# A change to a kernel

A Trainium2 kernel in Tile for eight cores. Each change is traced through the code before it is run; then its result is given, and at the end why.

## The inputs

From the reference program:

~~~python
kernel_name = 'mk_adaln_d1_jaxref_r4_d3448b'
~~~

The reference program's inputs, by name, type and shape, before any split over the cores:

~~~text
L0_attn_x: bfloat16 [2, 4096, 256]
L0_attn_f_in_proj: bfloat16 [1024, 256]
L0_attn_f_conv_w: bfloat16 [512, 1, 4]
L0_attn_f_conv_b: bfloat16 [512]
L0_attn_f_x_proj: bfloat16 [96, 512]
L0_attn_f_dt_w: bfloat16 [512, 64]
L0_attn_f_dt_b: bfloat16 [512]
L0_attn_f_A_log: bfloat16 [512, 16]
L0_attn_f_D: bfloat16 [512]
L0_attn_f_out_proj: bfloat16 [256, 512]
L0_attn_b_in_proj: bfloat16 [1024, 256]
L0_attn_b_conv_w: bfloat16 [512, 1, 4]
L0_attn_b_conv_b: bfloat16 [512]
L0_attn_b_x_proj: bfloat16 [96, 512]
L0_attn_b_dt_w: bfloat16 [512, 64]
L0_attn_b_dt_b: bfloat16 [512]
L0_attn_b_A_log: bfloat16 [512, 16]
L0_attn_b_D: bfloat16 [512]
L0_attn_b_out_proj: bfloat16 [256, 512]
L0_attn_ln_g: bfloat16 [256]
L0_attn_ln_b: bfloat16 [256]
L0_ffn_w1_w: bfloat16 [1024, 256]
L0_ffn_w1_s: bfloat16 [1024]
L0_ffn_w2_w: bfloat16 [1024, 256]
L0_ffn_w2_s: bfloat16 [1024]
L0_ffn_h1_w: bfloat16 [1024, 1024]
L0_ffn_h1_s: bfloat16 [1024]
L0_ffn_h2_w: bfloat16 [1024, 1024]
L0_ffn_h2_s: bfloat16 [1024]
L0_ffn_w3_w: bfloat16 [256, 1024]
L0_ffn_w3_s: bfloat16 [256]
L0_c: bfloat16 [2, 256]
L0_wmod: bfloat16 [256, 1536]
~~~

## The kernel

This version passes the check below.

~~~python
from concourse import mybir
import concourse.bass as bass
from concourse.kernels.custom_comms.mesh import tile_mesh_allgather_device, tile_mesh_alltoall_device
F = mybir.dt.float32
BF = mybir.dt.bfloat16
ACT = mybir.ActivationFunctionType
ALU = mybir.AluOpType
ALLC = ("core_a", "core_b", "hbm")
GROUPS = [list(range(8))]
EPS = 1e-5
NCH = 8
T = 512
def input_shard_spec():
    s = {
        "L0_attn_x": ("core_a", None, None),
        "L0_c": ("core_a", None),
        "L0_ffn_w3_w": (None, ALLC),
    }
    for n in ("w1", "w2", "h1", "h2"):
        s[f"L0_ffn_{n}_w"] = (ALLC, None)
        s[f"L0_ffn_{n}_s"] = (ALLC,)
    return s
def kernel(tc, ins, outs):
    nc = tc.nc
    V, S, G, PE, SP = nc.vector, nc.scalar, nc.gpsimd, nc.tensor, nc.sync
    ins = {k: v[(slice(None),) * len(v.shape)] for k, v in ins.items()}
    out = outs[0]
    x_in = ins["L0_attn_x"][0].rearrange("(n p) m -> n p m", p=128)
    pid_sp = SP.partition_id()
    dir_sp = (pid_sp // 2) % 2
    half_sp = pid_sp % 2
    k_sp = pid_sp % 4
    pid_v = V.partition_id()
    dir_v = (pid_v // 2) % 2
    pid_a = S.partition_id()
    dir_a = (pid_a // 2) % 2
    base_a = (pid_a // 4) * 4
    from contextlib import ExitStack
    es = ExitStack()
    with es:
        pool = lambda name, bufs, **k: es.enter_context(tc.tile_pool(name=name, bufs=bufs, **k))
        cst = pool("cst", 1)
        dram = pool("dram", 1, space=bass.MemoryType.DRAM)
        dramr = pool("dramr", 2, space=bass.MemoryType.DRAM)
        w1 = pool("w1", 1)
        w2 = pool("w2", 2)
        w3 = pool("w3", 3)
        wa = pool("wa", 4)
        psd = pool("psd", 2, space=bass.MemoryType.PSUM)
        psy = pool("psy", 1, space=bass.MemoryType.PSUM)
        psg = pool("psg", 2, space=bass.MemoryType.PSUM)
        def gbank(name="pg"):
            return psg.tile([128, 512], F, name=name, tag="pg")
        xin = {}
        def load_x(c):
            xt = w2.tile([128, 4, 256], BF, name="xt")
            for k in range(4):
                ti = 4 * c + k
                SP.dma_start(out=xt[:, k, :], in_=x_in[bass.ds(dir_sp * (31 - 2 * ti) + ti, 1)].rearrange("n p m -> (n p) m"))
            xin[c] = xt
        load_x(0)
        def staged(name, shape):
            d = dram.tile([2] + shape, BF, name=f"st_{name}")
            for i, p in enumerate(("f", "b")):
                (SP if i == 0 else S).dma_start(out=d[i], in_=ins[f"L0_attn_{p}_{name}"])
            return d
        st_ip = staged("in_proj", [1024, 256])
        st_cw = staged("conv_w", [512, 1, 4])
        st_cb = staged("conv_b", [512])
        st_xp = staged("x_proj", [96, 512])
        st_dw = staged("dt_w", [512, 64])
        st_db = staged("dt_b", [512])
        st_al = staged("A_log", [512, 16])
        st_D = staged("D", [512])
        st_op = staged("out_proj", [256, 512])
        cT = cst.tile([128, 2], BF, name="cT")
        SP.dma_start(out=cT[:], in_=ins["L0_c"].rearrange("o (b p) -> p (o b)", p=128))
        wmod = cst.tile([128, 2, 1536], BF, name="wmod")
        S.dma_start(out=wmod[:], in_=ins["L0_wmod"].rearrange("(b p) e -> p b e", p=128))
        I = cst.tile([128, 128], BF, name="I")
        IJ = cst.tile([128, 2, 128], BF, name="IJ")
        P = cst.tile([128, 128], BF, name="P")
        mask = cst.tile([128, 32], BF, name="mask")
        G.memset(IJ[:], 1.0)
        G.affine_select(out=IJ[:, 0, :], in_=IJ[:, 0, :], compare_op=ALU.is_equal, fill=0.0, base=0, pattern=[[-1, 128]], channel_multiplier=1)
        G.affine_select(out=IJ[:, 1, :], in_=IJ[:, 1, :], compare_op=ALU.is_equal, fill=0.0, base=-127, pattern=[[1, 128]], channel_multiplier=1)
        V.tensor_copy(I[:], IJ[:, 0, :])
        V.tensor_copy(P[:], IJ[:, bass.ds(dir_v, 1), :].rearrange("p a b -> p (a b)"))
        J = IJ[:, 1, :]
        V.tensor_reduce(out=mask[:], in_=IJ[:, 0, :].rearrange("p (q j) -> p j q", q=4), op=ALU.max, axis=mybir.AxisListType.X)
        ipx = w3.tile([128, 4, 256], BF, name="ipx", tag="h")
        ipz = w3.tile([128, 2, 256], BF, name="ipz", tag="hc")
        ipd = st_ip[bass.ds(dir_sp, 1)].rearrange("a (h p) m -> (a p) h m", p=128)
        own = half_sp * 2
        oth = 2 - half_sp * 2
        SP.dma_start(out=ipx[:, 0:2, :], in_=ipd[:, bass.ds(own, 2), :])
        SP.dma_start(out=ipx[:, 2:4, :], in_=ipd[:, bass.ds(oth, 2), :])
        SP.dma_start(out=ipz[:], in_=ipd[:, bass.ds(own + 4, 2), :])
        cw = cst.tile([128, 4, 4], BF, name="cw")
        cwd = st_cw[bass.ds(dir_sp, 1)].rearrange("a (h p) o k -> (a p) h (o k)", p=128)
        SP.dma_start(out=cw[:, 0:2, :], in_=cwd[:, bass.ds(own, 2), :])
        SP.dma_start(out=cw[:, 2:4, :], in_=cwd[:, bass.ds(oth, 2), :])
        cb = cst.tile([128, 4, 1], BF, name="cb")
        cbd = st_cb[bass.ds(dir_sp, 1)].rearrange("a (h p o) -> (a p) h o", p=128, o=1)
        SP.dma_start(out=cb[:, 0:2, :], in_=cbd[:, bass.ds(own, 2), :])
        SP.dma_start(out=cb[:, 2:4, :], in_=cbd[:, bass.ds(oth, 2), :])
        xp = w3.tile([96, 4, 128], BF, name="xp", tag="hc")
        xpd = st_xp[bass.ds(dir_sp, 1)].rearrange("a r (h c) -> (a r) h c", c=128)
        SP.dma_start(out=xp[:, 0:2, :], in_=xpd[:, bass.ds(own, 2), :])
        SP.dma_start(out=xp[:, 2:4, :], in_=xpd[:, bass.ds(oth, 2), :])
        dw = cst.tile([128, 2, 64], BF, name="dw")
        SP.dma_start(out=dw[:], in_=st_dw[bass.ds(dir_sp, 1)].rearrange("a (h p) r -> (a p) h r", p=128)[:, bass.ds(own, 2), :])
        al = cst.tile([128, 2, 16], BF, name="al")
        SP.dma_start(out=al[:], in_=st_al[bass.ds(dir_sp, 1)].rearrange("a (h p) r -> (a p) h r", p=128)[:, bass.ds(own, 2), :])
        dbD = cst.tile([128, 2, 2, 1], BF, name="dbD")
        for i, d in enumerate((st_db, st_D)):
            SP.dma_start(out=dbD[:, i], in_=d[bass.ds(dir_sp, 1)].rearrange("a (h p o) -> (a p) h o", p=128, o=1)[:, bass.ds(own, 2), :])
        opw = w3.tile([128, 2, 256], BF, name="opw", tag="hc")
        opd = st_op[bass.ds(dir_sp, 1)].rearrange("a (b p) (h c) -> (a p) b h c", p=128, c=256)
        SP.dma_start(out=opw[:].rearrange("p b (o c) -> p b o c", o=1), in_=opd[:, :, bass.ds(half_sp, 1), :])
        csf = cst.tile([128, 2], F, name="csf")
        S.activation(csf[:], cT[:], ACT.Silu)
        csp = cst.tile([128, 3, 2], BF, name="csp")
        r1 = cst.tile([128, 2], F, name="r1")
        r2 = cst.tile([128, 2], F, name="r2")
        V.tensor_copy(csp[:, 0], csf[:])
        V.tensor_sub(r1[:], csf[:], csp[:, 0])
        V.tensor_copy(csp[:, 1], r1[:])
        V.tensor_sub(r2[:], r1[:], csp[:, 1])
        V.tensor_copy(csp[:, 2], r2[:])
        pm = gbank()
        for i, v in enumerate((1, 0, 4, 3)):
            for mb in range(2):
                n = 0
                for part in range(3):
                    for kb in range(2):
                        PE.matmul(pm[:, i * 2 + mb:i * 2 + mb + 1], wmod[:, kb, v * 256 + mb * 128:v * 256 + mb * 128 + 128], csp[:, part, kb:kb + 1], start=(n == 0), stop=(n == 5))
                        n += 1
        modp = cst.tile([128, 4, 2], F, name="modp")
        V.tensor_copy(modp[:].rearrange("p a b -> p (a b)"), pm[:, 0:8])
        V.tensor_scalar_add(modp[:, 0:3:2, :], modp[:, 0:3:2, :], 1.0)
        CA, SA, CB, SB = (lambda mb, i=i: modp[:, i, mb:mb + 1] for i in range(4))
        cwf = cst.tile([128, 16], F, name="cwf")
        V.tensor_copy(cwf[:], cw[:].rearrange("p a b -> p (a b)"))
        cbf = cst.tile([128, 4], F, name="cbf")
        V.tensor_copy(cbf[:], cb[:].rearrange("p a b -> p (a b)"))
        dbDf = cst.tile([128, 2, 2], F, name="dbDf")
        V.tensor_copy(dbDf[:], dbD[:].rearrange("p a b o -> p a (b o)"))
        dg = wa.tile([128, 16, 128], BF, name="dg", tag="a")
        for i in range(16):
            (V if i % 2 == 0 else V).tensor_scalar_mul(dg[:, i, :], I[:], cwf[:, i:i + 1])
        Wt = cst.tile([128, 4, 2, 512], BF, name="Wt")
        for tap in range(4):
            for mb in range(2):
                pw = gbank()
                for g in range(4):
                    PE.matmul(pw[:, g * 128:(g + 1) * 128], ipx[:, g, mb * 128:(mb + 1) * 128], dg[:, g * 4 + tap, :], start=True, stop=True)
                if mb == 0:
                    V.tensor_copy(Wt[:, tap, mb, :], pw[:])
                else:
                    S.copy(Wt[:, tap, mb, :], pw[:])
        Wz = cst.tile([128, 2, 256], BF, name="Wz")
        pw = gbank()
        for mb in range(2):
            for g in range(2):
                PE.matmul(pw[:, mb * 256 + g * 128:mb * 256 + (g + 1) * 128], ipz[:, g, mb * 128:(mb + 1) * 128], I[:], start=True, stop=True)
        V.tensor_copy(Wz[:].rearrange("p a b -> p (a b)"), pw[:])
        xpA = cst.tile([128, 4, 80], BF, name="xpA")
        xpB = cst.tile([128, 4, 16], BF, name="xpB")
        pw = gbank()
        pw4 = pw[:, 0:384].rearrange("p (g c) -> p g c", g=4)
        for g in range(4):
            PE.matmul(pw4[:, g, :], xp[:, g, :], I[0:96, 0:96], start=True, stop=True)
        V.tensor_copy(xpA[:, :, 0:64], pw4[:, :, 0:64])
        V.tensor_copy(xpA[:, :, 64:80], pw4[:, :, 80:96])
        V.tensor_copy(xpB[:], pw4[:, :, 64:80])
        dwT = cst.tile([64, 2, 128], BF, name="dwT")
        pw = gbank()
        for g in range(2):
            PE.matmul(pw[0:64, g * 128:(g + 1) * 128], dw[:, g, :], I[:], start=True, stop=True)
        V.tensor_copy(dwT[:].rearrange("p a b -> p (a b)"), pw[0:64, 0:256])
        opT = cst.tile([128, 2, 256], BF, name="opT")
        pw = gbank()
        for g in range(2):
            for mb in range(2):
                PE.matmul(pw[:, g * 256 + mb * 128:g * 256 + (mb + 1) * 128], opw[:, mb, g * 128:(g + 1) * 128], I[:], start=True, stop=True)
        V.tensor_copy(opT[:].rearrange("p a b -> p (a b)"), pw[:])
        Aneg = cst.tile([128, 32], F, name="Aneg")
        S.activation(Aneg[:], al[:].rearrange("p a b -> p (a b)"), ACT.Exp)
        V.tensor_scalar_mul(Aneg[:], Aneg[:], -1.0)
        dD = cst.tile([128, 2, 128], BF, name="dD")
        for g in range(2):
            V.tensor_scalar_mul(dD[:, g, :], I[:], dbDf[:, 1, g:g + 1])
        nh = cst.tile([128, 4], F, name="nh")
        G.memset(nh[:], -0.5)
        halo = cst.tile([128, 2, 3], BF, name="halo")
        G.memset(halo[:], 0.0)
        hl = cst.tile([128, 2, 16], F, name="hl")
        V.memset(hl[:], 0.0)
        send = cst.tile([128, 8, 256], BF, name="send")
        G.memset(send[:], 0.0)
        wown = cst.tile([128, 22 * 128], BF, name="wown", tag="ev")
        wall = cst.tile([128, 8, 22 * 128], BF, name="wall")
        modb = cst.tile([128, 4, 256], F, name="modb")
        def prep_ffn():
            wn = {}
            for n, cols in (("w1", 256), ("w2", 256), ("h1", 1024), ("h2", 1024)):
                t = (w2 if cols == 1024 else w1).tile([128, cols], BF, name=f"nat_{n}", tag={"w1": "xn2_0", "w2": "xn2_1"}.get(n, "hA"))
                SP.dma_start(out=t[:], in_=ins[f"L0_ffn_{n}_w"])
                s1 = cst.tile([128, 1], BF, name=f"s_{n}")
                SP.dma_start(out=s1[:], in_=ins[f"L0_ffn_{n}_s"].rearrange("(p o) -> p o", o=1))
                s1f = cst.tile([128, 1], F, name=f"sf_{n}")
                V.tensor_copy(s1f[:], s1[:])
                d = cst.tile([128, 128], BF, name=f"d_{n}")
                V.tensor_scalar_mul(d[:], I[:], s1f[:])
                wn[n] = (t, d)
            t3 = cst.tile([128, 2, 128], BF, name="nat_w3")
            SP.dma_start(out=t3[:], in_=ins["L0_ffn_w3_w"].rearrange("(b p) k -> p b k", p=128))
            s3 = cst.tile([128, 2], BF, name="s_w3")
            SP.dma_start(out=s3[:], in_=ins["L0_ffn_w3_s"].rearrange("(b p) -> p b", p=128))
            s3f = cst.tile([128, 2], F, name="sf_w3")
            V.tensor_copy(s3f[:], s3[:])
            d3 = cst.tile([128, 2, 128], BF, name="d_w3")
            for b in range(2):
                V.tensor_scalar_mul(d3[:, b, :], I[:], s3f[:, b:b + 1])
            blocks = []
            for n, nb in (("w1", 2), ("w2", 2), ("h1", 8), ("h2", 8)):
                t, d = wn[n]
                blocks += [(t[:, k * 128:(k + 1) * 128], d[:]) for k in range(nb)]
            blocks += [(t3[:, b, :], d3[:, b, :]) for b in range(2)]
            yield
            for i0 in range(0, 22, 4):
                bl = blocks[i0:i0 + 4]
                pw = gbank()
                for i, (l, r) in enumerate(bl):
                    PE.matmul(pw[:, i * 128:(i + 1) * 128], l, r, start=True, stop=True)
                yield
                S.copy(wown[:, i0 * 128:(i0 + len(bl)) * 128], pw[:, 0:len(bl) * 128])
            tile_mesh_allgather_device(tc, wall[:], wown[:], "R P F -> S P R F", replica_groups=GROUPS)
            yield
            csb = cst.tile([128, 3, 2, 128], BF, name="csb", tag="recv4")
            V.tensor_copy(csb[:], csp[:].unsqueeze(3).broadcast_to([128, 3, 2, 128]))
            lnt = w2.tile([128, 2, 256], BF, name="lnt", tag="th")
            for i, n in enumerate(("ln_g", "ln_b")):
                SP.dma_start(out=lnt[:, i, :], in_=ins[f"L0_attn_{n}"].rearrange("(o m) -> o m", o=1).broadcast_to([128, 256]))
            def bc(v):
                pw = gbank()
                n = 0
                for part in range(3):
                    for kb in range(2):
                        PE.matmul(pw[:, 0:256], csb[:, part, kb, :], wmod[:, kb, v * 256:(v + 1) * 256], start=(n == 0), stop=(n == 5))
                        n += 1
                return pw
            def gate(pw, dst):
                sg = w1.tile([128, 256], F, name="sg", tag="t2")
                ab = w1.tile([128, 256], F, name="ab", tag="x1_0")
                V.tensor_scalar(sg[:], pw[:, 0:256], 0.0, 2.0, ALU.is_ge, ALU.mult)
                V.tensor_scalar_add(sg[:], sg[:], -1.0)
                V.tensor_mul(ab[:], sg[:], pw[:, 0:256])
                V.scalar_tensor_tensor(dst, ab[:], 0.25, sg[:], ALU.max, ALU.mult)
            ga = w1.tile([128, 256], F, name="ga", tag="d2")
            pw = bc(2)
            yield
            gate(pw, ga[:])
            pw = bc(5)
            yield
            gate(pw, modb[:, 3, :])
            yield
            V.tensor_mul(modb[:, 0, :], ga[:], lnt[:, 0, :])
            pw = bc(1)
            yield
            V.scalar_tensor_tensor(modb[:, 1, :], pw[:, 0:256], 1.0, ga[:], ALU.add, ALU.mult)
            pw = bc(0)
            yield
            V.tensor_add(modb[:, 2, :], pw[:, 0:256], lnt[:, 1, :])
            V.tensor_mul(modb[:, 2, :], modb[:, 2, :], ga[:])
            yield
            for r in range(8):
                G.tensor_mul(wall[:, r, 20 * 128:22 * 128], wall[:, r, 20 * 128:22 * 128], modb[:, 3, :])
                yield
        ch = {}
        def rstd(var_ap, n, eps, name):
            ve = w2.tile([128, 4], F, name="ve_" + name)
            V.tensor_scalar_add(ve[:, 0:n], var_ap, eps)
            rs = w2.tile([128, 4], F, name="rs_" + name)
            G.tensor_tensor(rs[:, 0:n], ve[:, 0:n], nh[:, 0:n], ALU.pow)
            return rs
        def norm(c):
            xt = xin.pop(c)
            st = w2.tile([128, 4, 6], F, name="st")
            mv = w2.tile([128, 4, 2], F, name="mv")
            for k in range(4):
                V.bn_stats(st[:, k, :], xt[:, k, :])
                if k == 1:
                    yield
            for k in range(4):
                V.bn_aggr(mv[:, k, :], st[:, k, :])
            rs = rstd(mv[:, :, 1], 4, EPS, "p")
            yield
            xn = xns[c] = w1.tile([128, 4, 256], BF, name="xn")
            for k in range(4):
                V.tensor_scalar(xn[:, k, :], xt[:, k, :], mv[:, k, 0:1], rs[:, k:k + 1], ALU.subtract, ALU.mult)
            if c + 2 < NCH:
                load_x(c + 2)
            yield
        xns = {}
        def prologue(c):
            d = ch[c] = {}
            xn = xns.pop(c)
            hT = w1.tile([128, 2, 3 + T], BF, name="hT")
            pts = []
            for mb in range(2):
                pt = gbank()
                pts.append(pt)
                for k in range(4):
                    PE.matmul(pt[:, k * 128:(k + 1) * 128], xn[:, k, mb * 128:(mb + 1) * 128], P[:], start=True, stop=True)
            yield
            G.tensor_copy(hT[:, :, 0:3], halo[:])
            for mb in range(2):
                S.activation(hT[:, mb, 3:], pts[mb][:], ACT.Identity, bias=SA(mb), scale=CA(mb))
            G.tensor_copy(halo[:], hT[:, :, T:T + 3])
            xz = w2.tile([128, 6, T], BF, name="xz")
            xi, zs = d["xi"], d["zs"] = xz[:, 0:4, :], xz[:, 4:6, :]
            for g0 in range(0, 4, 2):
                pts = []
                for g in range(g0, g0 + 2):
                    pt = gbank()
                    pts.append(pt)
                    n = 0
                    for tap in range(4):
                        for mb in range(2):
                            PE.matmul(pt[:], Wt[:, tap, mb, g * 128:(g + 1) * 128], hT[:, mb, tap:tap + T], start=(n == 0), stop=(n == 7))
                            n += 1
                yield
                for g in range(g0, g0 + 2):
                    S.activation(xz[:, g, :], pts[g - g0][:], ACT.Identity, bias=cbf[:, g:g + 1])
            yield
            pts = []
            for g in range(2):
                pt = gbank()
                pts.append(pt)
                for mb in range(2):
                    PE.matmul(pt[:], Wz[:, mb, g * 128:(g + 1) * 128], hT[:, mb, 3:3 + T], start=(mb == 0), stop=(mb == 1))
            yield
            for g in range(2):
                S.copy(xz[:, 4 + g, :], pts[g][:])
            xzf = xz[:].rearrange("p a b -> p (a b)")
            S.activation(xzf, xzf, ACT.Silu)
            yield
            pt = gbank()
            for g in range(4):
                PE.matmul(pt[0:80, :], xpA[:, g, :], xi[:, g, :], start=(g == 0), stop=(g == 3))
            pt2 = gbank()
            pb = pt2[:, 0:128].rearrange("p (b s) -> p b s", s=16)
            for b in range(8):
                for par in range(2):
                    for g in range(4):
                        PE.matmul(pb[64 * par:64 * par + 64, b, :], xi[:, g, b::8], xpB[:, g, :], start=(g == 0), stop=(g == 3))
            yield
            dcs = w1.tile([80, T], BF, name="dcs")
            S.copy(dcs[:], pt[0:80, :])
            dc = d["dc"] = dramr.tile([16, T], BF, name="dcd")
            SP.dma_start(out=dc[:], in_=dcs[64:80, :])
            BT = w2.tile([128, 8, 8], BF, name="BT")
            pv = pt2[:, 0:128].rearrange("p (b pp r s) -> p b pp r s", b=8, pp=4, r=2)
            for par in range(2):
                V.tensor_copy(BT[64 * par:64 * par + 64].rearrange("p b (pp s) -> p b pp s", pp=4), pv[64 * par:64 * par + 64, :, :, par, :])
            dgB = d["dgB"] = w2.tile([128, 8, 32, 8], BF, name="dgB")
            G.tensor_mul(dgB[:], mask[:].unsqueeze(1).unsqueeze(3).broadcast_to([128, 8, 32, 8]), BT[:].unsqueeze(2).broadcast_to([128, 8, 32, 8]))
            pts = []
            for g in range(2):
                pt = gbank()
                pts.append(pt)
                PE.matmul(pt[:], dwT[:, g, :], dcs[0:64, :], start=True, stop=True)
            yield
            dt = d["dt"] = w2.tile([128, 2, T], BF, name="dt")
            for g in range(2):
                S.activation(dt[:, g, :], pts[g][:], ACT.Softplus, bias=dbDf[:, 0, g:g + 1])
            u = w1.tile([128, 2, T], BF, name="u")
            for g in range(2):
                V.tensor_mul(u[:, g, :], dt[:, g, :], xi[:, g, :])
            yield
            uT = d["uT"] = w2.tile([128, 2, 8, 128], BF, name="uT")
            for g in range(2):
                pts = []
                for b0 in range(0, 8, 4):
                    pt = gbank()
                    pts.append(pt)
                    for b in range(4):
                        for par in range(2):
                            PE.matmul(pt[64 * par:64 * par + 64, b * 128:(b + 1) * 128], u[:, g, b0 + b::8], I[:], start=True, stop=True)
                yield
                for i, b0 in enumerate((0, 4)):
                    S.copy(uT[:, g, b0:b0 + 4, :].rearrange("p a b -> p (a b)"), pts[i][:])
            yield
        recv = {}
        NP = 16 * NCH
        A_, PD_, H_, HC_, CQ_, YAC_ = {}, {}, {}, {}, {}, {}
        def idx(n):
            return n // 16, (n % 16) // 2, n % 2
        def e_cq(n):
            c, p, g = idx(n)
            t = CQ_[n // 4] = w2.tile([128, 4, T], BF, name="Cq")
            SP.dma_start(out=t[:], in_=ch[c]["dc"][2 * p:2 * p + 4, :].unsqueeze(0).broadcast_to([128, 4, T]))
        def e_exp(n):
            c, p, g = idx(n)
            a = A_[n] = wa.tile([128, 2, T], F, name="a")
            for s in range(2):
                i = g * 16 + 2 * p + s
                S.activation(a[:, s, :], ch[c]["dt"][:, g, :], ACT.Exp, scale=Aneg[:, i:i + 1])
        def e_pd(n):
            c, p, g = idx(n)
            par, pp = p % 2, p // 2
            uT, dgB = ch[c]["uT"], ch[c]["dgB"]
            pd = PD_[n] = psd.tile([128, T, 2], F, name="pd")
            for b in range(8):
                for q in range(2):
                    r = 64 * par + 32 * q
                    PE.matmul(pd[:, q * 256 + b:(q + 1) * 256:8, :], uT[r:r + 32, g, b, :], dgB[r:r + 32, b, :, 2 * pp:2 * pp + 2], start=True, stop=True, skip_group_check=True)
        def e_scan(n):
            c, p, g = idx(n)
            h = H_[n] = w3.tile([128, 2, T], BF, name="h")
            a, pd = A_.pop(n), PD_.pop(n)
            for s in range(2):
                V.tensor_tensor_scan(h[:, s, :], a[:, s, :], pd[:, :, s], hl[:, g, 2 * p + s:2 * p + s + 1], ALU.mult, ALU.add)
        def e_hc(n):
            c, p, g = idx(n)
            h = H_.pop(n)
            hc = HC_[n] = w3.tile([128, 2, T], BF, name="hc")
            G.tensor_mul(hc[:], h[:], CQ_[n // 4][:, 2 * (p % 2):2 * (p % 2) + 2, :])
            if c + 1 < NCH:
                G.tensor_copy(hl[:, g, 2 * p:2 * p + 2], h[:, :, T - 1])
        def e_yac(n):
            c, p, g = idx(n)
            if p == 0:
                YAC_[c, g] = psy.tile([128, T], F, name=f"yac{g}")
                PE.matmul(YAC_[c, g][:], dD[:, g, :], ch[c]["xi"][:, g, :], start=True, stop=False, skip_group_check=True)
            hc = HC_.pop(n)
            for s in range(2):
                PE.matmul(YAC_[c, g][:], I[:], hc[:, s, :], start=False, stop=(p == 7 and s == 1), skip_group_check=True)
        def post(c):
            zs = ch[c]["zs"]
            yg = w1.tile([128, 2, T], BF, name="yg")
            for g in range(2):
                V.tensor_mul(yg[:, g, :], YAC_[c, g][:], zs[:, g, :])
                yield
            snd = send
            pos = []
            for k in range(0, 4, 2):
                po = gbank()
                pos.append(po)
                for kk in range(2):
                    for g in range(2):
                        PE.matmul(po[:, kk * 256:(kk + 1) * 256], yg[:, g, (k + kk) * 128:(k + kk + 1) * 128], opT[:, g, :], start=(g == 0), stop=(g == 1))
            yield
            for k in range(0, 4, 2):
                for kk in range(2):
                    slot = base_a + (k + kk) + dir_a * (3 - 2 * (k + kk))
                    S.copy(snd[:, bass.ds(slot, 1), :].rearrange("p a b -> p (a b)"), pos[k // 2][:, kk * 256:(kk + 1) * 256])
            rv = recv[c] = cst.tile([128, 8, 256], BF, name=f"recv{c}", tag=f"recv{c if c < 5 else 8 - c}")
            tile_mesh_alltoall_device(tc, rv[:], snd[:], replica_groups=GROUPS)
            yield
        def ffn(c):
            js = (c, NCH - 1 - c)
            last = c == NCH - 1
            x1s, xn2s, pfs, xos, ths = [], [], [], [], []
            for ji, j in enumerate(js):
                xo = w2.tile([128, 256], BF, name="xo")
                xos.append(xo)
                SP.dma_start(out=xo[:], in_=x_in[bass.ds(k_sp + 4 * j, 1)].rearrange("n p m -> (n p) m"))
            yield
            for ji, j in enumerate(js):
                pf = gbank()
                pfs.append(pf)
                rf, rb = recv[j], recv[NCH - 1 - j]
                for hh, (r_, M, sl) in enumerate(((rf, I[:], (0, 1, 4, 5)), (rb, J, (2, 3, 6, 7)))):
                    for n, s_ in enumerate(sl):
                        PE.matmul(pf[:, hh * 256:(hh + 1) * 256], M, r_[:, s_, :], start=(n == 0), stop=(n == 3))
            yield
            for ji in range(2):
                th = w2.tile([128, 512], BF, name="th")
                ths.append(th)
                S.activation(th[:], pfs[ji][:], ACT.Tanh, scale=0.5)
            yield
            def mixA(ji):
                xo, th = xos[ji], ths[ji]
                st = w2.tile([128, 2, 6], F, name="st2")
                mv = w2.tile([128, 2, 2], F, name="mv2")
                dd = w2.tile([128, 256], BF, name="dd")
                V.tensor_add(dd[:], th[:, 0:256], th[:, 256:512])
                V.bn_stats(st[:, 0, :], xo[:])
                V.bn_stats(st[:, 1, :], dd[:])
                for i in range(2):
                    V.bn_aggr(mv[:, i, :], st[:, i, :])
                ve = w2.tile([128, 2], F, name="ve2")
                V.tensor_scalar_add(ve[:, 0:1], mv[:, 0, 1:2], EPS)
                V.tensor_scalar_add(ve[:, 1:2], mv[:, 1, 1:2], 16 * EPS)
                rs = w2.tile([128, 2], F, name="rs2")
                G.tensor_tensor(rs[:], ve[:], nh[:, 0:2], ALU.pow)
                t3 = w2.tile([128, 256], BF, name="t3")
                G.tensor_add(t3[:], xo[:], modb[:, 2, :])
                mixd[ji] = (dd, mv, rs, t3)
            def mixB(ji):
                xo = xos[ji]
                dd, mv, rs, t3 = mixd[ji]
                t2 = w1.tile([128, 256], F, name="t2")
                V.scalar_tensor_tensor(t2[:], xo[:], mv[:, 0, 0:1], modb[:, 1, :], ALU.subtract, ALU.mult)
                V.scalar_tensor_tensor(t2[:], t2[:], rs[:, 0:1], t3[:], ALU.mult, ALU.add)
                d2 = w1.tile([128, 256], F, name="d2")
                V.scalar_tensor_tensor(d2[:], dd[:], mv[:, 1, 0:1], modb[:, 0, :], ALU.subtract, ALU.mult)
                x1 = w1.tile([128, 256], F, name="x1", tag=f"x1_{ji}")
                V.scalar_tensor_tensor(x1[:], d2[:], rs[:, 1:2], t2[:], ALU.mult, ALU.add)
                x1s.append(x1)
                st3 = w2.tile([128, 6], F, name="st3")
                mv3 = w2.tile([128, 2], F, name="mv3")
                V.bn_stats(st3[:], x1[:])
                V.bn_aggr(mv3[:], st3[:])
                mixd[ji] = (mv3, rstd(mv3[:, 1:2], 1, EPS, "f"))
            def mixC(ji):
                mv3, rs3 = mixd[ji]
                xn2 = w1.tile([128, 256], BF, name="xn2", tag=f"xn2_{ji}")
                V.tensor_scalar(xn2[:], x1s[ji][:], mv3[:, 0:1], rs3[:, 0:1], ALU.subtract, ALU.mult)
                xn2s.append(xn2)
            mixd = {}
            mixA(0)
            yield
            mixB(0)
            mixA(1)
            yield
            mixC(0)
            mixB(1)
            yield
            mixC(1)
            pt = gbank()
            for mb in range(2):
                for ji in range(2):
                    PE.matmul(pt[:, mb * 256 + ji * 128:mb * 256 + (ji + 1) * 128], xn2s[ji][:, mb * 128:(mb + 1) * 128], I[:], start=True, stop=True)
            yield
            h2 = w1.tile([128, 2, 256], BF, name="h2")
            for mb in range(2):
                V.tensor_scalar(h2[:, mb, :], pt[:, mb * 256:(mb + 1) * 256], CB(mb), SB(mb), ALU.mult, ALU.add)
            flat = lambda t, o: t[:, o:o + 2, :].rearrange("p a b -> p (a b)")
            hA = w2.tile([128, 8, 256], BF, name="hA", tag="hA")
            def l1(o, base):
                pt = gbank()
                for oo in range(2):
                    for k in range(2):
                        PE.matmul(pt[:, oo * 256:(oo + 1) * 256], wall[:, o + oo, (base + k) * 128:(base + k + 1) * 128], h2[:, k, :], start=(k == 0), stop=(k == 1))
                return pt
            if last:
                for o in range(0, 8, 2):
                    pa, pb = l1(o, 0), l1(o, 2)
                    S.activation(flat(hA, o), pa[:], ACT.Silu)
                    V.tensor_mul(flat(hA, o), flat(hA, o), pb[:])
            else:
                for o in range(0, 8, 4):
                    pts = [l1(o, 0), l1(o + 2, 0)]
                    yield
                    for i in range(2):
                        S.copy(flat(hA, o + 2 * i), pts[i][:])
                hAf = hA[:].rearrange("p a b -> p (a b)")
                S.activation(hAf, hAf, ACT.Silu)
                yield
                for o in range(0, 8, 4):
                    pts = [l1(o, 2), l1(o + 2, 2)]
                    yield
                    for i in range(2):
                        V.tensor_mul(flat(hA, o + 2 * i), flat(hA, o + 2 * i), pts[i][:])
                yield
            for base in (4, 12):
                hB = w2.tile([128, 8, 256], BF, name="hB", tag="hA")
                def lh(o):
                    pt = gbank()
                    for oo in range(2):
                        for k in range(8):
                            PE.matmul(pt[:, oo * 256:(oo + 1) * 256], wall[:, o + oo, (base + k) * 128:(base + k + 1) * 128], hA[:, k, :], start=(k == 0), stop=(k == 7))
                    return pt
                if last:
                    for o in range(0, 8, 2):
                        pt = lh(o)
                        S.activation(flat(hB, o), pt[:], ACT.Gelu)
                else:
                    for o in range(0, 8, 4):
                        pts = [lh(o), lh(o + 2)]
                        yield
                        for i in range(2):
                            S.copy(flat(hB, o + 2 * i), pts[i][:])
                    hBf = hB[:].rearrange("p a b -> p (a b)")
                    S.activation(hBf, hBf, ACT.Gelu)
                    yield
                hA = hB
            y = w1.tile([128, 2, 256], BF, name="y")
            pt = gbank()
            for ji in range(2):
                for k in range(8):
                    PE.matmul(pt[:, ji * 256:(ji + 1) * 256], hA[:, k, ji * 128:(ji + 1) * 128], wall[:, k, 20 * 128:22 * 128], start=(k == 0), stop=(k == 7))
            yield
            for ji in range(2):
                V.tensor_add(y[:, ji, :], pt[:, ji * 256:(ji + 1) * 256], x1s[ji][:])
            ev = cst.tile([128, 8, 512], BF, name="ev", tag="ev")
            tile_mesh_allgather_device(tc, ev[:], y[:].rearrange("p a b -> p (a b)"), "R P F -> S P R F", replica_groups=GROUPS)
            yield
            for b in range(2):
                for ji, j in enumerate(js):
                    SP.dma_start(out=out[b, 512 * j:512 * (j + 1), :].rearrange("(k p) m -> p k m", p=128), in_=ev[:, 4 * b:4 * b + 4, ji * 256:(ji + 1) * 256])
            yield
        def run(g):
            for _ in g:
                pass
        NORM = [-5, -4, -2]
        PRO = [0, 1, 2, 3, 4, 5, 7, 9, 10, 11, 12, 13]
        POST = [1, 2, 3, 4]
        FFN = [1, 6, 7, 8, 9, 10, 11, 12, 13, 14, 15, 16, 17, 18, 19, 20, 21, 22, 23, 24, 25, 31]
        FFN7 = [1, 6, 7, 8, 9, 10, 11, 12, 12, 13, 13, 13, 14, 14, 15, 15, 16, 16, 17, 17, 18, 24]
        PREP = [3, 5, 6, 8, 10, 13, 14, 15, 19, 21, 22, 24, 26, 29, 30, 35, 37, 38, 40, 42, 45, 46, 47, 48]
        sched = {}
        def plan(g, base, slots):
            for x in slots:
                sched.setdefault(base + x, []).append(g)
        M = mybir.EngineType
        with tc.manual_schedule(engines={M.Activation, M.PE, M.DVE, M.Pool}):
            load_x(1)
            run(norm(0))
            run(prologue(0))
            run(norm(1))
            for c in range(NCH):
                base = 16 * c
                if c > 0:
                    plan(post(c - 1), base, POST)
                if c + 1 < NCH:
                    plan(prologue(c + 1), base, PRO)
                if c + 2 < NCH:
                    plan(norm(c + 2), base + 16, NORM)
                if c >= 5:
                    plan(ffn(c - 1), base, FFN if c < 7 else FFN7)
            plan(prep_ffn(), 0, PREP)
            e_cq(0)
            e_exp(0)
            e_exp(1)
            e_pd(0)
            for i in range(NP):
                if i + 4 < NP and i % 4 == 0:
                    e_cq(i + 4)
                if i + 2 < NP:
                    e_exp(i + 2)
                if i + 1 < NP:
                    e_pd(i + 1)
                if i >= 2:
                    e_yac(i - 2)
                e_scan(i)
                e_hc(i)
                for g_ in sched.pop(i, []):
                    next(g_, None)
            e_yac(NP - 2)
            e_yac(NP - 1)
            fin = post(NCH - 1)
            run(fin)
            for k in sorted(sched):
                for g_ in sched[k]:
                    next(g_, None)
            run(ffn(NCH - 1))
~~~

## The check

Each version is built for the chip and then run in the instruction-level simulator with its race detector on. The run must end, and the outputs must be finite and agree with the reference within bounds. A version can fail by a data race, a semaphore race, a deadlock, NaN or inf, wrong values, a read of memory that it has not written, or a refusal by the build. The simulator fills memory that was never written with NaN and refuses most reads of bytes that still belong to an earlier tile. Tile gives a tile its slot at its first write; tiles of one tag take their slots in the order in which the code first writes them, while other ready work may be reordered; a deadlock over slots is found when the kernel is built.

## Change 1, to the kernel above

~~~diff
--- before.py
+++ after.py
@@ -45,10 +45,11 @@
         w1 = pool("w1", 1)
         w2 = pool("w2", 2)
         w3 = pool("w3", 3)
+        w4 = pool("w4", 4)
         wa = pool("wa", 4)
         psd = pool("psd", 2, space=bass.MemoryType.PSUM)
         psy = pool("psy", 1, space=bass.MemoryType.PSUM)
-        psg = pool("psg", 2, space=bass.MemoryType.PSUM)
+        psg = pool("psg", 3, space=bass.MemoryType.PSUM)
         def gbank(name="pg"):
             return psg.tile([128, 512], F, name=name, tag="pg")
         xin = {}
@@ -253,7 +254,7 @@
                 return pw
             def gate(pw, dst):
                 sg = w1.tile([128, 256], F, name="sg", tag="t2")
-                ab = w1.tile([128, 256], F, name="ab", tag="x1_0")
+                ab = w2.tile([128, 256], F, name="ab", tag="x1_0")
                 V.tensor_scalar(sg[:], pw[:, 0:256], 0.0, 2.0, ALU.is_ge, ALU.mult)
                 V.tensor_scalar_add(sg[:], sg[:], -1.0)
                 V.tensor_mul(ab[:], sg[:], pw[:, 0:256])
@@ -308,6 +309,7 @@
             d = ch[c] = {}
             xn = xns.pop(c)
             hT = w1.tile([128, 2, 3 + T], BF, name="hT")
+            G.tensor_copy(hT[:, :, 0:3], halo[:])
             pts = []
             for mb in range(2):
                 pt = gbank()
@@ -315,26 +317,21 @@
                 for k in range(4):
                     PE.matmul(pt[:, k * 128:(k + 1) * 128], xn[:, k, mb * 128:(mb + 1) * 128], P[:], start=True, stop=True)
             yield
-            G.tensor_copy(hT[:, :, 0:3], halo[:])
             for mb in range(2):
                 S.activation(hT[:, mb, 3:], pts[mb][:], ACT.Identity, bias=SA(mb), scale=CA(mb))
-            G.tensor_copy(halo[:], hT[:, :, T:T + 3])
             xz = w2.tile([128, 6, T], BF, name="xz")
             xi, zs = d["xi"], d["zs"] = xz[:, 0:4, :], xz[:, 4:6, :]
-            for g0 in range(0, 4, 2):
-                pts = []
-                for g in range(g0, g0 + 2):
-                    pt = gbank()
-                    pts.append(pt)
-                    n = 0
-                    for tap in range(4):
-                        for mb in range(2):
-                            PE.matmul(pt[:], Wt[:, tap, mb, g * 128:(g + 1) * 128], hT[:, mb, tap:tap + T], start=(n == 0), stop=(n == 7))
-                            n += 1
-                yield
-                for g in range(g0, g0 + 2):
-                    S.activation(xz[:, g, :], pts[g - g0][:], ACT.Identity, bias=cbf[:, g:g + 1])
-            yield
+            for g in range(4):
+                pt = gbank()
+                for tap in range(4):
+                    for mb in range(2):
+                        PE.matmul(pt[:], Wt[:, tap, mb, g * 128:(g + 1) * 128], hT[:, mb, tap:tap + T], start=(tap == 0 and mb == 0), stop=(tap == 3 and mb == 1), skip_group_check=True)
+                    if tap == 1:
+                        yield
+                if g == 0:
+                    G.tensor_copy(halo[:], hT[:, :, T:T + 3])
+                yield
+                S.activation(xz[:, g, :], pt[:], ACT.Identity, bias=cbf[:, g:g + 1])
             pts = []
             for g in range(2):
                 pt = gbank()
@@ -366,7 +363,8 @@
             for par in range(2):
                 V.tensor_copy(BT[64 * par:64 * par + 64].rearrange("p b (pp s) -> p b pp s", pp=4), pv[64 * par:64 * par + 64, :, :, par, :])
             dgB = d["dgB"] = w2.tile([128, 8, 32, 8], BF, name="dgB")
-            G.tensor_mul(dgB[:], mask[:].unsqueeze(1).unsqueeze(3).broadcast_to([128, 8, 32, 8]), BT[:].unsqueeze(2).broadcast_to([128, 8, 32, 8]))
+            half_dgB = lambda b0: G.tensor_mul(dgB[:, b0:b0 + 4], mask[:].unsqueeze(1).unsqueeze(3).broadcast_to([128, 4, 32, 8]), BT[:, b0:b0 + 4].unsqueeze(2).broadcast_to([128, 4, 32, 8]))
+            half_dgB(0)
             pts = []
             for g in range(2):
                 pt = gbank()
@@ -376,6 +374,7 @@
             dt = d["dt"] = w2.tile([128, 2, T], BF, name="dt")
             for g in range(2):
                 S.activation(dt[:, g, :], pts[g][:], ACT.Softplus, bias=dbDf[:, 0, g:g + 1])
+            half_dgB(4)
             u = w1.tile([128, 2, T], BF, name="u")
             for g in range(2):
                 V.tensor_mul(u[:, g, :], dt[:, g, :], xi[:, g, :])
@@ -397,11 +396,11 @@
         NP = 16 * NCH
         A_, PD_, H_, HC_, CQ_, YAC_ = {}, {}, {}, {}, {}, {}
         def idx(n):
-            return n // 16, (n % 16) // 2, n % 2
+            return n // 16, n % 8, (n // 8) % 2
         def e_cq(n):
             c, p, g = idx(n)
-            t = CQ_[n // 4] = w2.tile([128, 4, T], BF, name="Cq")
-            SP.dma_start(out=t[:], in_=ch[c]["dc"][2 * p:2 * p + 4, :].unsqueeze(0).broadcast_to([128, 4, T]))
+            t = CQ_[n] = w4.tile([128, 2, T], BF, name="Cq")
+            SP.dma_start(out=t[:], in_=ch[c]["dc"][2 * p:2 * p + 2, :].unsqueeze(0).broadcast_to([128, 2, T]))
         def e_exp(n):
             c, p, g = idx(n)
             a = A_[n] = wa.tile([128, 2, T], F, name="a")
@@ -427,13 +426,13 @@
             c, p, g = idx(n)
             h = H_.pop(n)
             hc = HC_[n] = w3.tile([128, 2, T], BF, name="hc")
-            G.tensor_mul(hc[:], h[:], CQ_[n // 4][:, 2 * (p % 2):2 * (p % 2) + 2, :])
+            G.tensor_mul(hc[:], h[:], CQ_.pop(n)[:])
             if c + 1 < NCH:
                 G.tensor_copy(hl[:, g, 2 * p:2 * p + 2], h[:, :, T - 1])
         def e_yac(n):
             c, p, g = idx(n)
             if p == 0:
-                YAC_[c, g] = psy.tile([128, T], F, name=f"yac{g}")
+                YAC_[c, g] = psy.tile([128, T], F, name="yac")
                 PE.matmul(YAC_[c, g][:], dD[:, g, :], ch[c]["xi"][:, g, :], start=True, stop=False, skip_group_check=True)
             hc = HC_.pop(n)
             for s in range(2):
@@ -445,18 +444,15 @@
                 V.tensor_mul(yg[:, g, :], YAC_[c, g][:], zs[:, g, :])
                 yield
             snd = send
-            pos = []
             for k in range(0, 4, 2):
                 po = gbank()
-                pos.append(po)
                 for kk in range(2):
                     for g in range(2):
                         PE.matmul(po[:, kk * 256:(kk + 1) * 256], yg[:, g, (k + kk) * 128:(k + kk + 1) * 128], opT[:, g, :], start=(g == 0), stop=(g == 1))
-            yield
-            for k in range(0, 4, 2):
+                yield
                 for kk in range(2):
                     slot = base_a + (k + kk) + dir_a * (3 - 2 * (k + kk))
-                    S.copy(snd[:, bass.ds(slot, 1), :].rearrange("p a b -> p (a b)"), pos[k // 2][:, kk * 256:(kk + 1) * 256])
+                    S.copy(snd[:, bass.ds(slot, 1), :].rearrange("p a b -> p (a b)"), po[:, kk * 256:(kk + 1) * 256])
             rv = recv[c] = cst.tile([128, 8, 256], BF, name=f"recv{c}", tag=f"recv{c if c < 5 else 8 - c}")
             tile_mesh_alltoall_device(tc, rv[:], snd[:], replica_groups=GROUPS)
             yield
@@ -471,17 +467,14 @@
             yield
             for ji, j in enumerate(js):
                 pf = gbank()
-                pfs.append(pf)
                 rf, rb = recv[j], recv[NCH - 1 - j]
                 for hh, (r_, M, sl) in enumerate(((rf, I[:], (0, 1, 4, 5)), (rb, J, (2, 3, 6, 7)))):
                     for n, s_ in enumerate(sl):
                         PE.matmul(pf[:, hh * 256:(hh + 1) * 256], M, r_[:, s_, :], start=(n == 0), stop=(n == 3))
-            yield
-            for ji in range(2):
+                yield
                 th = w2.tile([128, 512], BF, name="th")
                 ths.append(th)
-                S.activation(th[:], pfs[ji][:], ACT.Tanh, scale=0.5)
-            yield
+                S.activation(th[:], pf[:], ACT.Tanh, scale=0.5)
             def mixA(ji):
                 xo, th = xos[ji], ths[ji]
                 st = w2.tile([128, 2, 6], F, name="st2")
@@ -508,7 +501,7 @@
                 V.scalar_tensor_tensor(t2[:], t2[:], rs[:, 0:1], t3[:], ALU.mult, ALU.add)
                 d2 = w1.tile([128, 256], F, name="d2")
                 V.scalar_tensor_tensor(d2[:], dd[:], mv[:, 1, 0:1], modb[:, 0, :], ALU.subtract, ALU.mult)
-                x1 = w1.tile([128, 256], F, name="x1", tag=f"x1_{ji}")
+                x1 = w2.tile([128, 256], F, name="x1", tag=f"x1_{ji}")
                 V.scalar_tensor_tensor(x1[:], d2[:], rs[:, 1:2], t2[:], ALU.mult, ALU.add)
                 x1s.append(x1)
                 st3 = w2.tile([128, 6], F, name="st3")
@@ -553,20 +546,17 @@
                     S.activation(flat(hA, o), pa[:], ACT.Silu)
                     V.tensor_mul(flat(hA, o), flat(hA, o), pb[:])
             else:
-                for o in range(0, 8, 4):
-                    pts = [l1(o, 0), l1(o + 2, 0)]
+                for o in range(0, 8, 2):
+                    pt = l1(o, 0)
                     yield
-                    for i in range(2):
-                        S.copy(flat(hA, o + 2 * i), pts[i][:])
+                    S.copy(flat(hA, o), pt[:])
                 hAf = hA[:].rearrange("p a b -> p (a b)")
                 S.activation(hAf, hAf, ACT.Silu)
                 yield
-                for o in range(0, 8, 4):
-                    pts = [l1(o, 2), l1(o + 2, 2)]
+                for o in range(0, 8, 2):
+                    pt = l1(o, 2)
                     yield
-                    for i in range(2):
-                        V.tensor_mul(flat(hA, o + 2 * i), flat(hA, o + 2 * i), pts[i][:])
-                yield
+                    V.tensor_mul(flat(hA, o), flat(hA, o), pt[:])
             for base in (4, 12):
                 hB = w2.tile([128, 8, 256], BF, name="hB", tag="hA")
                 def lh(o):
@@ -580,11 +570,10 @@
                         pt = lh(o)
                         S.activation(flat(hB, o), pt[:], ACT.Gelu)
                 else:
-                    for o in range(0, 8, 4):
-                        pts = [lh(o), lh(o + 2)]
+                    for o in range(0, 8, 2):
+                        pt = lh(o)
                         yield
-                        for i in range(2):
-                            S.copy(flat(hB, o + 2 * i), pts[i][:])
+                        S.copy(flat(hB, o), pt[:])
                     hBf = hB[:].rearrange("p a b -> p (a b)")
                     S.activation(hBf, hBf, ACT.Gelu)
                     yield
@@ -607,11 +596,11 @@
         def run(g):
             for _ in g:
                 pass
-        NORM = [-5, -4, -2]
-        PRO = [0, 1, 2, 3, 4, 5, 7, 9, 10, 11, 12, 13]
-        POST = [1, 2, 3, 4]
-        FFN = [1, 6, 7, 8, 9, 10, 11, 12, 13, 14, 15, 16, 17, 18, 19, 20, 21, 22, 23, 24, 25, 31]
-        FFN7 = [1, 6, 7, 8, 9, 10, 11, 12, 12, 13, 13, 13, 14, 14, 15, 15, 16, 16, 17, 17, 18, 24]
+        NORM = [-7, -5, -3]
+        PRO = [-1, 0, 1, 2, 3, 4, 5, 6, 7, 8, 9, 10, 11, 12, 13, 14, 15]
+        POST = [-7, 1, 2, 3, 4]
+        FFN = [1, 8, 9, 10, 11, 12, 13, 14, 14, 15, 15, 16, 17, 17, 18, 18, 19, 20, 21, 22, 23, 24, 25, 26, 27, 28, 29, 30, 36]
+        FFN7 = [1, 8, 9, 10, 11, 11, 12, 12, 13, 13, 13, 14, 14, 14, 15, 15, 15, 16, 16, 16, 16, 16, 17, 17, 17, 17, 17, 18, 18, 19, 24]
         PREP = [3, 5, 6, 8, 10, 13, 14, 15, 19, 21, 22, 24, 26, 29, 30, 35, 37, 38, 40, 42, 45, 46, 47, 48]
         sched = {}
         def plan(g, base, slots):
@@ -628,32 +617,37 @@
                 if c > 0:
                     plan(post(c - 1), base, POST)
                 if c + 1 < NCH:
-                    plan(prologue(c + 1), base, PRO)
+                    g_ = prologue(c + 1)
+                    if c == 0:
+                        next(g_)
+                    plan(g_, base, PRO[1:] if c == 0 else PRO)
                 if c + 2 < NCH:
                     plan(norm(c + 2), base + 16, NORM)
                 if c >= 5:
                     plan(ffn(c - 1), base, FFN if c < 7 else FFN7)
             plan(prep_ffn(), 0, PREP)
-            e_cq(0)
+            fin = post(NCH - 1)
+            plan(fin, NP, POST[:1])
+            for n in range(3):
+                e_cq(n)
             e_exp(0)
             e_exp(1)
             e_pd(0)
             for i in range(NP):
-                if i + 4 < NP and i % 4 == 0:
-                    e_cq(i + 4)
-                if i + 2 < NP:
-                    e_exp(i + 2)
                 if i + 1 < NP:
                     e_pd(i + 1)
                 if i >= 2:
                     e_yac(i - 2)
                 e_scan(i)
                 e_hc(i)
+                if i + 3 < NP:
+                    e_cq(i + 3)
                 for g_ in sched.pop(i, []):
                     next(g_, None)
+                if i + 2 < NP:
+                    e_exp(i + 2)
             e_yac(NP - 2)
             e_yac(NP - 1)
-            fin = post(NCH - 1)
             run(fin)
             for k in sorted(sched):
                 for g_ in sched[k]:
~~~

### Trace

**Step 1. The hunks.**
- Pools: new `w4` (4 buffers); `psg` goes from 2 to 3.
- `ab` and `x1` move from `w1` to `w2`, tags `x1_0`, `x1_1`.
- `prologue`: the `hT` halo copy moves up, the `halo` save moves after group 0's taps, and conv runs one bank at a time with a yield inside the accumulation.
- `dgB` is built in two halves.
- `idx` now gives p = n % 8, g = (n // 8) % 2. `Cq` is [128, 2, T], one per n.
- `yac` is one tag.
- `post`, the `ffn` tanh and the `ffn` layers use single banks.
- Slot lists are new, `e_exp` and `e_cq` move in the loop, and `fin` is planned early.

**Step 2. PSUM space.** `pd` is 512·2·4 = 4096 B, two banks, times 2 = 4. `yac` takes 1 and `pg` 3. That makes 8, the page's bank count.

**Step 3. SBUF space.** Bytes per partition, tags at their maximum and rounded to 32:
- `cst`: 104608 (`wall` 45056, five `recv` 20480, `Wt` 8192, `ev` 8192, `wmod` 6144, `send` 4096, `modb` 4096, small tiles 8352).
- `w1`: 14368. `w2`: 27744·2 = 55488.
- `w3`: 4096·3 = 12288. `wa`: 4096·4 = 16384. `w4`: 2048·4 = 8192.

The total is 211328. The Trainium skill gives about 208 KiB usable, so about 1,500 B remain. Any scratch taken inside the mesh helpers is not printed.

**Step 4. Segment counts.** `prologue` yields once after `pts`, 8 times in the conv loop, then Wz, Silu, xpA, dt, u, uT twice, and the end: 17. `PRO` has 17 entries; for c = 0 one `next(g_)` plus 16. `post` yields 5 against 5. `ffn` yields 29; `FFN` has 29 and `FFN7` 31, and the surplus calls are `next(g_, None)`, hence empty.

**Step 5. Is each prologue product written before use?** For c+1, with rel = i − 16c:
- `dc` is written at rel 11; `e_cq(i + 3)` first reads it at rel 13.
- `dt` is written at rel 12; `e_exp(i + 2)` reads at rel 14, after `sched`.
- `dgB` halves come at rel 11 and 12. `uT` g = 0 is copied at rel 14, and `e_pd` of the next chunk at rel 15 has g = 0 for its first eight n.
- `uT` g = 1 is copied at rel 15, needed from n = 16(c+1)+8.

Each product named is written before its use.

**Step 6. Single-bank `yac`.** For c = 3: `e_yac(55)` runs at i = 57 and finishes g = 0. `post(3)` slot −7 is key 64 − 7 = 57, after it, and reads `YAC_[3,0]`. `e_yac(56)` at i = 58 reuses the bank, waiting on that V read. `e_yac(63)` at 65 precedes slot 1 (key 65), and `e_yac(64)` at 66 follows. For the last chunk, `fin` is at key 121 = 112 + 9; `run(fin)` follows `e_yac(NP - 1)`. No read precedes its sums.

**Step 7. `Cq`.** Three are issued first, then `e_cq(i + 3)` after `e_hc(i)`: at most 3 live in 4 slots. Row 2p+2 ≤ 16 fits `dc`. `hc` multiplies matching [128, 2, T] shapes. `hl` still carries state per (g, p), with writer and reader 16 pairs apart.

**Step 8. `hT`, `halo`, `xz`.** `hT`'s last matmul is at rel 8; the next write is rel 15. `halo` is saved at rel 1, read at the next rel 15. `xz(c+1)` is first written at rel 2, and the `zs` read of chunk c−1 by `post` is at rel 1. Two slots suffice.

**Step 9. The split accumulation.** Taps 0–1 and 2–3 go to one `pt`, `start` only at tap 0, mb 0. The skill states that `first_mm` clears a bank and quadrants; other groups between the halves use other banks, as `pt` is held until its activation. The sum survives.

**Step 10. Can three `pg` slots deadlock?** Chunks 0–2 with `prep_ffn`: at i = 8, 10, 13, 19, 24 the live count reaches 3, never 4. At i = 15, `prologue(1)` releases before `prologue(2)` takes two, and prep then releases one.

Chunk 6, base 96, has two `ffn` overlapping. At key 104 `ffn(4)` holds 1, `prologue(7)` 2, and `ffn(5)` asks for a fourth. PE stops there. The next ACT work is `e_exp(106)`, then `ffn(4)`'s `S.copy` at 105; that reads matmuls already issued, so a bank is freed. At 105 the next request is met by the Wz copies; at 106 by `ffn(5)`'s second tanh, whose `pf` came earlier.

At 109 the fourth request waits on `V.tensor_add` at 110, behind `e_scan(110)`. Its `pd(110)` was issued at the start of i = 109, its `a` at 108, and `hc(107)` was consumed by `e_yac(107)` at 109, all before the stop. No cycle forms. After 111 there is no prologue, and at most 2 are live.

**Step 11. Overlapping `ffn` tiles.** `x1_0` of `ffn(5)` is written at 107 while `ffn(4)` reads its own at 110: two buffers are needed, and `w2` gives them. `hA` of `ffn(5)` is first written at 110, after the last read at 109. For `ffn(6)` the write at 125 takes the slot freed at 123. `h2`: 98 against 110, and 114 against 124. `recv` reuse: `post(5)` at 100 after `ffn(4)`'s reads at 88–89; `post(6)` at 116 after 104–105; `post(7)` after 120–121.

**Step 12. `ev`, one buffer.** `ffn(5)` gathers at 126 and stores at 96 + 36 = 132. `ffn(6)` gathers at 112 + 18 = 130, thus before that store in code order. Does this hang? The second gather must wait for the release of the first `ev`, which needs the store. The store is `SP.dma_start`; SP is not in `manual_schedule`'s engines, and the store needs only the gather at 126. It is ready work that may go ahead of 130. The release follows, so the printed lines form no cycle; the helper's own instructions are not printed.

**Step 13. `ab` and operands.** `ab` and `x1` share tag `x1_0` in `w2` with the same shape. Split `dgB` and `Cq` operands on G are all SBUF, so the skill's ban on PSUM for GpSimd is not touched.

**Step 14. Weighing.** No read before its write and no lost sum appeared. The riskiest access is the `ev` reuse at 130 ahead of the store at 132, closed by the store's freedom on SP; next come the fourth `pg` requests, closed by ACT and V releases that need no later PE work. The margin of about 1,500 B is thin but positive. The forecast is a pass, with a slot deadlock as the leading alternative.

Verdict before the run: it passes the check (chance of passing: 72 in 100).

### Result

The version passed the check.

## Why change 1 passed

A near version deadlocked:

~~~text
concourse.bass_interp.DeadlockException: Deadlock detected!
Tile xt_1334 (needed by I-1335, InstDMACopy from kernel.py::60) is waiting for a slot of tag 'xt' (without tag= or offset=, a tile's tag is its name) of pool 'w2' (bufs=2); all of that tag's slots are held by xt_406, xt_626.
Tile yac_1102 (needed by I-1103, InstMatmult from kernel.py::436) is waiting for a slot of tag 'yac' (without tag= or offset=, a tile's tag is its name) of pool 'psy' (bufs=1); all of that tag's slots are held by yac_758.
[cut]
~~~

From that version to this one:

~~~diff
--- before.py
+++ after.py
@@ -599,5 +599,5 @@
         NORM = [-7, -5, -3]
         PRO = [-1, 0, 1, 2, 3, 4, 5, 6, 7, 8, 9, 10, 11, 12, 13, 14, 15]
-        POST = [0, 2, 3, 4, 5]
+        POST = [-7, 1, 2, 3, 4]
         FFN = [1, 8, 9, 10, 11, 12, 13, 14, 14, 15, 15, 16, 17, 17, 18, 18, 19, 20, 21, 22, 23, 24, 25, 26, 27, 28, 29, 30, 36]
         FFN7 = [1, 8, 9, 10, 11, 11, 12, 12, 13, 13, 13, 14, 14, 14, 15, 15, 15, 16, 16, 16, 16, 16, 17, 17, 17, 17, 17, 18, 18, 19, 24]
@@ -627,4 +627,6 @@
                     plan(ffn(c - 1), base, FFN if c < 7 else FFN7)
             plan(prep_ffn(), 0, PREP)
+            fin = post(NCH - 1)
+            plan(fin, NP, POST[:1])
             for n in range(3):
                 e_cq(n)
@@ -647,5 +649,5 @@
             e_yac(NP - 2)
             e_yac(NP - 1)
-            run(post(NCH - 1))
+            run(fin)
             for k in sorted(sched):
                 for g_ in sched[k]:
~~~

The tightest place is the single accumulator bank: `YAC_[c, g] = psy.tile([128, T], F, name="yac")`, pool `psy`, one buffer. Both g halves of a chunk now share it, so the g = 1 half cannot start until `post` has read the g = 0 half.

The passing `POST` starts at -7. For chunk 0 that is key 9: `e_yac(7)` is issued at i = 9, then `V.tensor_mul(yg[:, g, :], YAC_[c, g][:], zs[:, g, :])`, then `e_yac(8)` at i = 10. `pd(9)` was issued at i = 8, so that read needs no later PE work. `plan(fin, NP, POST[:1])` gives the last chunk the same, at key 121.

In the near version `POST` begins at 0, so the read stands at key 16, after `e_scan(16)`. At i = 10 PE stops for the bank. `pd(11)` is already out, so `e_scan(11)` can run, but the `xpB` matmuls of `prologue(1)` at i = 10 and `pd(12)` are behind the stop. DVE therefore stalls at the `BT` copy of i = 11, which reads those `xpB` sums, ahead of `e_scan(12)`, and never reaches the read at key 16. The message names the two tiles: yac_1102 waits, yac_758 holds the slot. The `xt` line is likely a consequence, its readers being on the stalled DVE.

The rule comes from code and message: on manually ordered engines, a slot's releasing read must not depend on work queued behind its waiter. The earlier passing kernel had separate tags, `yac{g}`.

On a chip. No chip run of this version is shown, and a pass in the simulator leaves that open.

The trace in hindsight. The forecast was right. Step 6 decided it: keys 57 and 121 recount correctly, and it names the V read that `e_yac(56)` waits for, though not why that read can run without later PE work. Step 10 is incomplete: its list of keys where three banks are live leaves out keys such as 11, 14, 26, 27 and 29, and at 110 the ACT copies of `uT` can free a bank for the fourth request as well as `V.tensor_add`. The space total of 211328 B, the yield counts 17, 5 and 29, and keys 126, 130 and 132 also recount correctly.

Step 14 ranks `ev` as riskiest, while the near run shows the `yac` order was. Step 12 rested on an unprinted helper and on SP work moving ahead; step 3 left helper scratch open. The pass settles that the build fits and that neither `ev` nor the `pg` slots deadlock.

To carry over. When two accumulators are merged into one single-buffer tag under a manual engine order, check that the read which frees the first needs nothing queued behind the second's first write, in the last trip too.
